# A change to a kernel

A Trainium2 kernel in Tile. Each change is traced through the code before it is run; then its result is given, and at the end why.

## The inputs

From the reference program:

~~~python
kernel_name = 'mk_adaln_d1_jaxref_r4_122d72'
_drawn_inputs = setup_inputs
def setup_inputs(seed: int=0):
    np.random.seed(seed)
    _w = jnp.asarray
    def _L0_attn_setup():
        import jax, jax.numpy as jnp
        import numpy as np
        EMBED_DIM = 256
        NUM_HEADS = 16
        DEPTH = 12
        HEAD_DIM = EMBED_DIM // NUM_HEADS // 2
        LAMBDA_INIT = float(0.8 - 0.6 * np.exp(-0.3 * DEPTH))
        B, T = (2, 512)
        key = jax.random.key(seed)
        ks = jax.random.split(key, 10)
        s = 0.02
        return {'query': jax.random.normal(ks[0], (B, T, EMBED_DIM), jnp.float32), 'Wq': jax.random.normal(ks[1], (EMBED_DIM, EMBED_DIM), jnp.float32) * s, 'Wk': jax.random.normal(ks[2], (EMBED_DIM, EMBED_DIM), jnp.float32) * s, 'Wv': jax.random.normal(ks[3], (EMBED_DIM, EMBED_DIM), jnp.float32) * s, 'Wo': jax.random.normal(ks[4], (EMBED_DIM, EMBED_DIM), jnp.float32) * s, 'lambda_q1': jax.random.normal(ks[5], (HEAD_DIM,), jnp.float32) * 0.1, 'lambda_k1': jax.random.normal(ks[6], (HEAD_DIM,), jnp.float32) * 0.1, 'lambda_q2': jax.random.normal(ks[7], (HEAD_DIM,), jnp.float32) * 0.1, 'lambda_k2': jax.random.normal(ks[8], (HEAD_DIM,), jnp.float32) * 0.1, 'subln_w': jnp.ones((2 * HEAD_DIM,), jnp.float32)}
    _L0_attn_in = _L0_attn_setup()
    def _L0_ffn_setup():
        import jax, jax.numpy as jnp
        import numpy as np
        B, T, D, E, H, K = (4, 512, 256, 8, 512, 2)
        key = jax.random.key(seed)
        k0, k1, k2, k3 = jax.random.split(key, 4)
        x = jax.random.normal(k0, (B, T, D), dtype=jnp.float32)
        router_w = jax.random.normal(k1, (E, D), dtype=jnp.float32) * D ** (-0.5)
        w1 = jax.random.normal(k2, (E, D, H), dtype=jnp.float32) * D ** (-0.5)
        w2 = jax.random.normal(k3, (E, H, D), dtype=jnp.float32) * H ** (-0.5)
        return {'x': x, 'router_w': router_w, 'w1': w1, 'w2': w2}
    _L0_ffn_in = _L0_ffn_setup()
    _L0_c = _w((lambda *s: np.random.randn(*s).astype(np.float32) * 0.05)(4, 256))
    _L0_wmod = _w((lambda *s: np.random.randn(*s).astype(np.float32) * 0.05)(256, 6 * 256) * 256 ** (-0.5))
    _d = {'L0_attn_query': _L0_attn_in['query'], 'L0_attn_Wq': _L0_attn_in['Wq'], 'L0_attn_Wk': _L0_attn_in['Wk'], 'L0_attn_Wv': _L0_attn_in['Wv'], 'L0_attn_Wo': _L0_attn_in['Wo'], 'L0_attn_lambda_q1': _L0_attn_in['lambda_q1'], 'L0_attn_lambda_k1': _L0_attn_in['lambda_k1'], 'L0_attn_lambda_q2': _L0_attn_in['lambda_q2'], 'L0_attn_lambda_k2': _L0_attn_in['lambda_k2'], 'L0_attn_subln_w': _L0_attn_in['subln_w'], 'L0_ffn_router_w': _L0_ffn_in['router_w'], 'L0_ffn_w1': _L0_ffn_in['w1'], 'L0_ffn_w2': _L0_ffn_in['w2'], 'L0_c': _L0_c, 'L0_wmod': _L0_wmod}
    _x0 = _d['L0_attn_query']
    _d['L0_attn_query'] = jax.random.normal(jax.random.fold_in(jax.random.key(seed), 1), (4, 1024, 256), dtype=_x0.dtype)
    del _x0
    return _d
def setup_inputs(seed=0):
    import zlib
    import numpy as np
    out = dict(_drawn_inputs(seed))
    spreads = {'L0_attn_subln_w': (1.0, 0.6)}
    factors = {'L0_attn_Wq': 2.776,
     'L0_attn_lambda_q1': 200.0,
     'L0_attn_lambda_k1': 8.0,
     'L0_attn_lambda_q2': 56.616,
     'L0_attn_lambda_k2': 54.752}
    for name, (base, spread) in spreads.items():
        noise = np.random.default_rng([zlib.crc32(name.encode()), seed]).standard_normal(out[name].shape)
        drawn = base * np.exp(spread * noise) if base else spread * noise
        out[name] = jnp.asarray(drawn.astype(out[name].dtype))
    for name, factor in factors.items():
        out[name] = (out[name] * factor).astype(out[name].dtype)
    return out
~~~

## The kernel

This version passes the check below. Parts that the changes do not touch are left out, as marked.

~~~python
import math
from contextlib import ExitStack, nullcontext
import concourse.bass as bass
import concourse.tile as tile
from concourse import mybir
from concourse.bass import ds
from concourse.masks import make_identity
from concourse._compat import with_exitstack
F32 = mybir.dt.float32
FR = mybir.dt.float32r
I32 = mybir.dt.int32
U32 = mybir.dt.uint32
# ... lines 13 to 16 left out
PSUM = bass.MemoryType.PSUM
DRAM = bass.MemoryType.DRAM
B, T, D = 4, 1024, 256
NT = B * T
NS, HD = 32, 8
NE, FF = 8, 512
SCALE = HD ** -0.5
LAMBDA_INIT = float(0.8 - 0.6 * math.exp(-0.3 * 12))
EPS = 1e-5
BOUND2 = 900.0
# ... lines 27 to 33 stand in the diff
    ctx: ExitStack,
    tc: tile.TileContext,
    x: bass.AP,
    wqT: bass.AP,
    wkT: bass.AP,
    wvT: bass.AP,
    woT: bass.AP,
    lam4: bass.AP,
    subln: bass.AP,
    rwT: bass.AP,
    w1: bass.AP,
    w2: bass.AP,
    cT: bass.AP,
    wmod: bass.AP,
    out: bass.AP,
    dbg=None,
# ... lines 50 to 57 stand in the diff
    ident = const.tile([128, 128], F32, name="ident")
    make_identity(nc, ident)
    iota_f = const.tile([128, 128], F32, name="iota_f")
    G.iota(iota_f, pattern=[[1, 128]], base=0, channel_multiplier=0,
           allow_small_or_imprecise_dtypes=True)
    part_f = const.tile([128, 1], F32, name="part_f")
    G.iota(part_f, pattern=[[0, 1]], base=0, channel_multiplier=1,
           allow_small_or_imprecise_dtypes=True)
    part8 = const.tile([128, 1], I32, name="part8")
    G.iota(part8, pattern=[[0, 1]], base=0, channel_multiplier=1)
    V.tensor_scalar(part8, part8, 3, None, ALU.arith_shift_right)
    part8f = const.tile([128, 1], F32, name="part8f")
    V.tensor_copy(part8f, part8)
    upper = const.tile([128, 128], F32, name="upper")
# ... lines 72 to 93 stand in the diff
    V.tensor_scalar(pi_[:, 1:2], pi_[:, 1:2], 5, 1, ALU.logical_shift_right, ALU.bitwise_and)
    pf_ = const.tile([128, 2], F32, name="pf_")
    V.tensor_copy(pf_, pi_)
    onr = const.tile([128, 2], F32, name="onr")
    for p in range(2):
        V.tensor_scalar(onr[:, p : p + 1], pf_[:, 1:2], float(p), None, ALU.is_equal)
        V.scalar_tensor_tensor(onr[:, p : p + 1], pf_[:, 0:1], 12.0, onr[:, p : p + 1],
                               ALU.is_equal, ALU.mult)
    QD = dram.tile([B * 8, 4, 32, T], F32, name="QD")
    KD = dram.tile([B * 8, 4, 24, T], F32, name="KD")
# ... lines 104 to 131 stand in the diff
        xt = p1.tile([128, 4, D], F32, name="xt", bufs=2)
# ... lines 133 to 138 stand in the diff
        xt = load_x(b, hf)
        st = p2.tile([128, 4, 6], F32, name="st")
        mv = p2.tile([128, 4, 2], F32, name="mv")
        for t in range(4):
            V.bn_stats(st[:, t, :], xt[:, t, :])
            V.bn_aggr(mv[:, t, :], st[:, t, :])
# ... lines 145 to 176 stand in the diff
                V.tensor_tensor(lo, ps, hi.bitcast(F32), ALU.subtract)
                dst = XD[b * 8 + 4 * c : b * 8 + 4 * c + 4].rearrange("g j r t -> (g j) r t")
                for n, src in enumerate((hi, lo, hi) if side else (hi, hi, lo)):
                    SY.dma_start(dst[:, 8 * n : 8 * n + 8, tk], src.bitcast(F32))
                sq = p2.tile([128, 512], FR, name="sq", bufs=4)
                G.tensor_tensor(sq, hi.bitcast(F32), hi.bitcast(F32), ALU.mult)
                sqs.append(sq)
                yield 1
            yield 1
            pn = mp.tile([32, 512], F32, name="m")
# ... lines 187 to 192 stand in the diff
        norms.append(b)
        if norms.count(b) == 2 and not act:
            add(later(shift, b), 2)
        if hold:
            yield "hold"
# ... lines 198 to 207 stand in the diff
            for t in range(2):
                o_ = vs[:, t, 0:272].rearrange("p (h c) -> p h c", c=17)[:, :, 0:16]
                i_ = ps[:, t].rearrange("p (h c) -> p h c", c=16)
                (S.copy if act and t else V.tensor_copy)(o_, i_)
            SY.dma_start(VD[b][:, k0 : k0 + 2, :], vs)
            yield 1
    def shift(b):
        qq = qqs[b]
        nm2 = p2.tile([32, 2], F32, name="nm2")
        V.tensor_reduce(nm2, nmax[:, :, b, :], AX.X, ALU.max)
        V.tensor_scalar(nm2, nm2, TINY, None, ALU.add)
        V.tensor_tensor(flg[:, b : b + 1], nm2[:, 0:1], nm2[:, 1:2], ALU.mult)
# ... lines 220 to 229 stand in the diff
            tk = slice(h * 512, h * 512 + 512)
            mhi = p2.tile([32, 512], FR, name="mhi")
            mlo = p2.tile([32, 512], FR, name="mlo")
            V.tensor_copy(mhi, qq[:, tk])
            V.tensor_tensor(mlo, qq[:, tk], mhi.bitcast(F32), ALU.subtract)
            for n, src in enumerate((mhi, mlo)):
                SY.dma_start(dst[:, 24 + n, tk], src.bitcast(F32))
    def set_flag(n, b0, b1, mp):
        f = p2.tile([32, B], F32, name="f")
        V.tensor_scalar(f[:, b0:b1], flg[:, b0:b1], BOUND2, None, ALU.is_le)
        V.tensor_scalar(f[:, b0:b1], f[:, b0:b1], -1.0, 1.0, ALU.mult, ALU.add)
        pf = mp.tile([1, B], F32, name="m")
        P.matmul(pf[:, b0:b1], ones[:32, 0:1], f[:, b0:b1], start=True, stop=True)
        ff = p2.tile([1, 1], F32, name="ff")
# ... lines 244 to 251 stand in the diff
    def load_q(qt, i, hf):
        SY.dma_start(qt.bitcast(F32), QD[i].rearrange("j r t -> (j r) t")[
            :, hf * 512 : hf * 512 + 512])
    def load_qk(u, g):
        b, hf = units[u]
        cur["k"] = kks[g % 2]
        load_k(cur["k"], b * 8 + g)
        cur["q"] = qk.tile([128, 512], FR, name="qt")
        load_q(cur["q"], b * 8 + g, hf)
        if hf == 0 and g == 0:
            for n in range(0, 8, 2):
                SY.dma_start(va[b % 2][:, n : n + 2, :], VD[b][:, n : n + 2, :])
    def exact_shift(n, b0, b1):
        load_qk(2 * b0, 0)
        flag = nc.values_load(flag_i[0:1, n : n + 1], min_val=0, max_val=NS)
        with tc.If(flag > 0):
            with tc.tile_pool(name=f"ex{n}", bufs=1) as ex:
                with tc.For_i(b0 * 8, b1 * 8) as i:
                    qe = ex.tile([128, T], FR, name="qe")
                    ke = ex.tile([128, T], FR, name="ke")
                    SY.dma_start(qe.bitcast(F32), QD[ds(i, 1)].rearrange("o j r t -> (o j r) t"))
                    for j in range(4):
                        SY.dma_start(ke.bitcast(F32)[32 * j : 32 * j + 24, :],
                                     KD[ds(i, 1)][:, j].rearrange("o r t -> (o r) t"))
                    mx = ex.tile([128, 4, 8], F32, name="mx")
                    for j in range(4):
                        for q in range(8):
                            ps = psS.tile([128, 2, 512], F32, name="s")
                            for h in range(2):
                                P.matmul(ps[:, h, :],
# ... lines 282 to 284 left out
                            V.tensor_reduce(mx[:, j, q : q + 1], ps, AX.XY, ALU.max)
                    pm = psM.tile([32, 128], F32, name="m")
                    P.transpose(pm, mx.rearrange("p j n -> p (j n)"), ident)
                    mn = ex.tile([32, 128], F32, name="mn")
                    V.tensor_scalar(mn, pm, -1.0, None, ALU.mult)
                    eh = ex.tile([32, 128], FR, name="eh")
                    el = ex.tile([32, 128], FR, name="el")
                    V.tensor_copy(eh, mn)
                    V.tensor_tensor(el, mn, eh.bitcast(F32), ALU.subtract)
                    for r, src in enumerate((eh, el)):
                        SY.dma_start(
                            QD[ds(i, 1)].rearrange("g j r (n q) -> (g j) r n q", q=128)[:, 24 + r],
                            src.bitcast(F32),
                        )
                load_q(cur["q"], b0 * 8, 0)
    with tc.tile_pool(name="su", bufs=1) as su, tc.tile_pool(
        name="bps", bufs=6, space=PSUM
    ) as bps, tc.tile_pool(name="sups", bufs=1, space=PSUM) as sps:
        ct = su.tile([128, 2, B], F32, name="ct")
        wm = su.tile([128, 2, 6 * D], F32, name="wm")
        S.dma_start(ct, cT.rearrange("(c p) b -> p c b", p=128))
        for c in range(2):
            S.dma_start(wm[:, c, 0:512], wmod[c * 128 : c * 128 + 128, 0:512])
        gens = [prep(0, hf, bps, 1, True) for hf in range(2)]
# ... lines 309 to 321 stand in the diff
        S.dma_start(sl, subln)
        si = su.tile([128, 2, B], F32, name="si")
        S.activation(si, ct, AF.Exp, scale=-1.0)
        V.tensor_scalar(si, si, 1.0, None, ALU.add)
        V.reciprocal(si, si)
        V.tensor_tensor(si, si, ct, ALU.mult)
        pc = sps.tile([128, 2, 2, B], F32, name="pc")
        for n, j in enumerate((1, 0)):
            for f in range(2):
                for c in range(2):
                    P.matmul(pc[:, n, f, :], wm[:, c, j * D + f * 128 : j * D + f * 128 + 128],
                             si[:, c, :], start=(c == 0), stop=(c == 1))
        V.tensor_scalar(modc[:, 0], pc[:, 0], 1.0, None, ALU.add)
        V.tensor_copy(modc[:, 1], pc[:, 1])
        def modulation_rows():
            rows = su.tile([B, 4, D], F32, name="rows")
            for h2 in range(2):
                pb = sps.tile([B, 2, D], F32, name="pb")
                for n in range(2):
                    j = (2, 4, 3, 5)[h2 * 2 + n]
                    for c in range(2):
                        P.matmul(pb[:, n, :], si[:, c, :], wm[:, c, j * D : j * D + D],
                                 start=(c == 0), stop=(c == 1))
                g_, o_, dst = pb[:, h2, :], pb[:, 1 - h2, :], rows[:, 3 * h2, :]
                sg = su.tile([B, D], F32, name="sg")
                V.tensor_scalar(sg, g_, 0.0, 2.0, ALU.is_ge, ALU.mult)
                V.tensor_scalar(sg, sg, -1.0, None, ALU.add)
                V.tensor_tensor(dst, g_, sg, ALU.mult)
                V.scalar_tensor_tensor(dst, dst, 0.25, sg, ALU.max, ALU.mult)
                V.tensor_scalar(rows[:, 1 + h2, :], o_, float(1 - h2), None, ALU.add)
            S.dma_start(mrows, rows)
            lp = su.tile([128, 2, HD], F32, name="lp")
            V.tensor_tensor(lp, lt[:, 0:2, :], lt[:, 2:4, :], ALU.mult)
            ls = su.tile([128, 2], F32, name="ls")
            V.tensor_reduce(ls, lp, AX.X, ALU.add)
            S.activation(ls, ls, AF.Exp)
            lam = su.tile([128, 1], F32, name="lam")
            V.tensor_tensor(lam, ls[:, 0:1], ls[:, 1:2], ALU.subtract)
            V.tensor_scalar(lam, lam, LAMBDA_INIT, -1.0, ALU.add, ALU.mult)
            V.memset(coef, 1.0)
            cv = coef.rearrange("p t (h s) -> p t h s", s=2)
# ... lines 363 to 368 stand in the diff
                if next(g_) == "hold":
                    live.remove(g_)
        shift(0)
        set_flag(0, 0, 1, bps)
        for g_ in gens:
            for _ in g_:
                pass
        last = P_last()
        with tc.issue_after(last):
            modulation_rows()
    psS = pool("psS", 3, PSUM)
    psO = pool("psO", 1, PSUM)
    psM = pool("psM", 1, PSUM)
    exact_shift(0, 0, 1)
    groups = []
    ugrp = {}
    u0 = 0
    for gi, nu in enumerate(GROUPS):
        nt = nu * 4
        NB = 2 * nt + NE - 1
        g = dict(units=range(u0, u0 + nu), nt=nt, NB=NB, i=gi, done=0, next=0, ready=False)
        g["h2d"] = dram.tile([nt * 128, D], F32, name=f"h2d{gi}")
        g["ysd"] = dram.tile([NB * 128, D], F32, name=f"ysd{gi}")
        for nm, shp, dt in (("oh", [128, nt, 2, NE], F32), ("rk", [128, nt, 2], F32),
                            ("wk", [128, nt, 2], F32), ("run", [128, NE], F32),
                            ("ids", [128, NB], I32), ("dst", [128, nt * 2], I32),
                            ("be", [128, NB], I32)):
            g[nm] = rt.tile(shp, dt, name=f"{nm}{gi}")
        V.memset(g["run"], 0.0)
        groups.append(g)
# ... lines 399 to 401 left out
    x2d = [dram.tile([512, D], F32, name=f"x2d{u}") for u in range(8)]
    def group_post(g, oe, U):
        yield 2
        pt = psM.tile([128, 4, 128], F32, name="m")
        for t in range(4):
            P.transpose(pt[:, t, :], oe[:, t * 128 : t * 128 + 128], ident)
        p4 = pt.rearrange("p t (j c) -> p t j c", c=32)
        rd = po2.tile([128, 4, 4], F32, name="rd")
        V.reciprocal(rd, p4[:, :, :, 16])
        V.tensor_tensor(rd, rd, coef, ALU.mult)
        tm = po2.tile([128, 4, 4, 16], F32, name="tm")
        V.tensor_tensor(tm, p4[:, :, :, 0:16], rd.unsqueeze(3).to_broadcast([128, 4, 4, 16]), ALU.mult)
        t5 = tm.rearrange("p t (h s) c -> p t h s c", s=2)
        for h in range(2):
            V.tensor_tensor(U[:, :, g * 32 + 16 * h : g * 32 + 16 * h + 16],
                            t5[:, :, h, 0, :], t5[:, :, h, 1, :], ALU.add)
        yield 1
    def unit_post(u, U, grp):
        b, hf = units[u]
# ... lines 421 to 427 stand in the diff
            return bc[:, n, :].unsqueeze(1).to_broadcast([128, 2, D])
        for tp in range(2):
            xr = po2.tile([128, 2, D], F32, name="xr")
            SY.dma_start(xr, x[r0 + tp * 256 : r0 + tp * 256 + 256, :].rearrange(
                "(t p) d -> p t d", p=128))
            Ut = U[:, tp * 2 : tp * 2 + 2, :]
            sq = po2.tile([128, 2, D], F32, name="usq", bufs=1)
            V.tensor_scalar(sq, Ut, -2e19, 2e19, ALU.max, ALU.min)
            V.scalar_tensor_tensor(sq, sq, 2.0 ** -16, sq, ALU.mult, ALU.mult)
            ss = po2.tile([128, 2, 16], F32, name="ss")
            V.tensor_reduce(ss, sq.rearrange("p t (h c) -> p t h c", c=16), AX.X, ALU.add)
            fin = po2.tile([128, 2, 16], F32, name="fin")
            V.tensor_scalar(fin, ss, SQ_MAX, None, ALU.is_le)
# ... lines 441 to 466 stand in the diff
            SY.dma_start(x2d[u][tp * 256 : tp * 256 + 256, :].rearrange("(t p) d -> p t d", p=128), x2)
            st = po2.tile([128, 2, 6], F32, name="st2")
            mv = po2.tile([128, 2, 2], F32, name="mv2")
            for t in range(2):
                V.bn_stats(st[:, t, :], x2[:, t, :])
                V.bn_aggr(mv[:, t, :], st[:, t, :])
# ... lines 473 to 480 stand in the diff
                                ALU.subtract, ALU.mult)
            V.tensor_tensor(h2, h2, bcast(1), ALU.mult)
            V.tensor_tensor(h2, h2, bcast(2), ALU.add)
            n = n0 + tp * 2
            SY.dma_start(grp["h2d"][n * 128 : n * 128 + 256, :].rearrange("(t p) d -> p t d", p=128), h2)
            yield 3
            pt = psM.tile([128, 2, 2, 128], F32, name="m")
            for t in range(2):
                for c in range(2):
                    P.transpose(pt[:, t, c, :], h2[:, t, c * 128 : c * 128 + 128], ident)
            hT = po2.tile([128, 2, 2, 128], F32, name="UT")
            V.tensor_copy(hT, pt)
            yield 2
            pr = psM.tile([128, 2, NE], F32, name="m")
            for t in range(2):
                for c in range(2):
                    P.matmul(pr[:, t, :], hT[:, t, c, :], rw_s[:, c, :],
                             start=(c == 0), stop=(c == 1))
            lg = po2.tile([128, 2, NE], F32, name="lg")
            V.tensor_copy(lg, pr)
            mx = po2.tile([128, 2, NE], F32, name="mx8")
            ix = po2.tile([128, 2, NE], U32, name="ix8")
            for t in range(2):
                V.max_with_indices(mx[:, t, :], ix[:, t, :], lg[:, t, :])
            dd = po2.tile([128, 2, 2], F32, name="dd")
            V.tensor_tensor(dd[:, :, 0], mx[:, :, 1], mx[:, :, 0], ALU.subtract)
            S.activation(dd[:, :, 1], dd[:, :, 0], AF.Exp)
            V.tensor_scalar(dd[:, :, 0], dd[:, :, 1], 1.0, None, ALU.add)
            wk = grp["wk"][:, n : n + 2, :]
            V.reciprocal(wk[:, :, 0], dd[:, :, 0])
# ... lines 511 to 536 left out
    def group_route(grp):
        nt, NB, gi = grp["nt"], grp["NB"], grp["i"]
# ... lines 539 to 554 left out
        V.tensor_copy(grp["dst"], db)
        di = rt.tile([128, n2], I32, name="di")
        bf = rt.tile([128, n2], F32, name="bf")
        V.tensor_scalar(di, grp["dst"], 7, None, ALU.arith_shift_right)
        V.tensor_copy(bf, di)
        V.scalar_tensor_tensor(db, bf, -128.0, db, ALU.mult, ALU.add)
        V.tensor_tensor(bm, cum.unsqueeze(1).to_broadcast([128, NB, NE]),
                        iota_f[:, 0:NB].unsqueeze(2).to_broadcast([128, NB, NE]), ALU.is_le)
        bs = rt.tile([128, NB], F32, name="bs")
        V.tensor_reduce(bs, bm, AX.X, ALU.add)
        V.tensor_scalar(bs, bs, float(NE - 1), None, ALU.min)
        V.tensor_copy(grp["be"], bs)
        yield 2
        pi = psM.tile([128, NB], F32, name="m")
        for n in range(nt):
            tid = rt.tile([128, 1], F32, name="tid", bufs=2)
            V.tensor_scalar(tid, part_f, 128.0 * n, None, ALU.add)
            for k in range(2):
                m = n * 2 + k
                oa = rt.tile([128, 128], F32, name="oa", bufs=2)
                ob = rt.tile([128, NB], F32, name="ob", bufs=2)
                V.tensor_scalar(oa, iota_f, db[:, m : m + 1], None, ALU.is_equal)
                V.tensor_scalar(ob, iota_f[:, 0:NB], bf[:, m : m + 1], tid, ALU.is_equal, ALU.mult)
                P.matmul(pi, oa, ob, start=(m == 0), stop=(m == n2 - 1))
        V.tensor_copy(grp["ids"], pi)
        grp["ready"] = True
        yield -1
    behind = []
    def gather(grp, i):
        xg = mo.tile([128, D], F32, name="xg", bufs=3)
# ... lines 585 to 629 stand in the diff
        SY.dma_start(grp["ysd"][i * 128 : i * 128 + 128, :], y)
        grp["done"] += 1
        yield 1
    def combine(grp):
        for u in grp["units"]:
            b = units[u][0]
            gb = mo.tile([128, D], F32, name="gb")
            SY.dma_start(gb, mrows[b : b + 1, 3, :].to_broadcast([128, D]))
            for t in range(4):
                n = (u - grp["units"][0]) * 4 + t
                ya = mo.tile([128, D], F32, name="ya")
                yb = mo.tile([128, D], F32, name="yb")
                xr = mo.tile([128, D], F32, name="xc")
                for k, y_ in enumerate((ya, yb)):
                    G.indirect_dma_start(
                        out=y_[:, :], out_offset=None, in_=grp["ysd"][:, :],
                        in_offset=bass.IndirectOffsetOnAxis(
                            ap=grp["dst"][:, 2 * n + k : 2 * n + k + 1], axis=0))
                SY.dma_start(xr, x2d[u][t * 128 : t * 128 + 128, :])
                V.tensor_scalar(ya, ya, grp["wk"][:, n, 0:1], None, ALU.mult)
                V.scalar_tensor_tensor(ya, yb, grp["wk"][:, n, 1:2], ya, ALU.mult, ALU.add)
                V.tensor_tensor(ya, ya, gb, ALU.mult)
                V.tensor_tensor(xr, xr, ya, ALU.add)
                SY.dma_start(out[u * 512 + t * 128 : u * 512 + t * 128 + 128, :], xr)
                yield -1
    def scores(u, g, kt):
# ... lines 656 to 659 left out
        qt, kk = cur["q"], cur["k"]
        ex = []
        for a in range(2):
            ps = psS.tile([128, 2, 512], F32, name="s")
            for jj in range(2):
                j = 2 * a + jj
                P.matmul(ps[:, jj, :], kk[jj][64 * a : 64 * a + KR, kt * 128 : kt * 128 + 128],
                         qt[64 * a : 64 * a + KR, :], start=True, stop=True)
            pe = pb_.tile([128, 2, 512], F32, name="pe")
            S.activation(pe, ps, AF.Exp)
            ex.append(pe)
        return ex
    def pv(u, g, kt, ex):
        b, hf = units[u]
        if kt == 0:
            cur["O"] = psO.tile([128, 512], F32, name="o")
        O = cur["O"]
        first = None
        for j in (2, 3, 0, 1):
            h = 2 * g + j // 2
            with tc.issue_after(first) if first is not None else nullcontext():
                mm = P.matmul(O[32 * j : 32 * j + 32, :], va[b % 2][:, kt, h * 17 : h * 17 + 32],
                              ex[j // 2][:, j % 2, :], start=(kt == 0), stop=(kt == 7),
                              skip_group_check=True)
            first = first or mm.ins
        cur["last"] = mm.ins
# ... lines 686 to 692 stand in the diff
            if g == 7:
                add(unit_post(u, cur["U"], grp), 1, 4)
    side = []
    def add(gen, prio, delay=0):
        side.append([prio, cur["si"] + delay, gen, False])
        side.sort(key=lambda e: e[0])
    def advance():
        bank, dry = 1, 2
        for ent in list(side):
            if ent[1] > cur["si"] or not (bank if ent[3] else dry):
                continue
            if ent[3]:
                bank -= 1
            else:
                dry -= 1
            d = next(ent[2], None)
            if d is None:
                side.remove(ent)
            else:
                ent[1], ent[3] = cur["si"] + abs(d), d > 0
    def run_steps(steps):
        pend = None
        for s in steps + [None]:
            ex = scores(*s) if s is not None else None
            if pend is not None:
                pv(*pend[0], pend[1])
                with tc.issue_after(cur["last"]):
                    advance()
                cur["si"] += 1
# ... lines 722 to 724 left out
    def chain(*gens):
        for g_ in gens:
            yield from g_
    def later(f, *a):
        yield f is set_flag and 1 or -1
        f(*a)
        yield -1
    for hf in range(2):
        add(chain(*[prep(b, hf, psM, 0) for b in range(1, B)]), 2)
    add(chain(*[later(pad_rows, b) for b in range(1, B)]), 3, 4)
    run_steps(steps_of([0, 1]))
    while any(e[0] == 2 for e in side):
        advance()
        cur["si"] += 1
    assert not any(e[0] == 2 for e in side)
    set_flag(1, 1, B, psM)
# ... lines 741 to 773 stand in the diff
    last = cur["last"]
    while n < len(todo) or live or side:
        advance()
        if combos and combos[0]["done"] == combos[0]["NB"]:
            add(combine(combos.pop(0)), 5)
        while len(got) < 2 and n + len(got) < len(todo) and todo[n + len(got)][0]["ready"]:
            got.append(gather(*todo[n + len(got)]))
        for gen in list(live):
            with tc.issue_after(last):
                if next(gen, None) is None:
                    live.remove(gen)
# ... lines 785 to 791 stand in the diff
            last = P_last()
            live.append(gen)
        cur["si"] += 1
def _layout(inputs):
    import numpy as np
    f = lambda n: np.asarray(inputs[n])
    lam = [f("L0_attn_lambda_" + n) for n in ("q1", "q2", "k1", "k2")]
    a = {
        "x": f("L0_attn_query").reshape(NT, D),
        "wqT": f("L0_attn_Wq").T,
        "wkT": f("L0_attn_Wk").T,
        "wvT": f("L0_attn_Wv").T,
        "woT": f("L0_attn_Wo").T,
        "lam4": np.stack(lam),
        "subln": np.tile(f("L0_attn_subln_w"), 8).reshape(128, 1),
        "rwT": f("L0_ffn_router_w").T,
        "w1": f("L0_ffn_w1"),
        "w2": f("L0_ffn_w2"),
        "cT": f("L0_c").T,
# ... lines 811 to 813 left out
def kernel(**inputs):
    import concourse.bacc as _bacc
    from concourse.bass_utils import run_bass_kernel_spmd as _run
    nc = _bacc.Bacc("TRN2", target_bir_lowering=False, num_devices=1)
    arrays = _layout(inputs)
    args = [
        nc.dram_tensor(n, a.shape, mybir.dt.from_np(a.dtype), kind="ExternalInput").ap()
# ... lines 821 to 827 left out
~~~

## The check

Each version is built for the chip and then run in the instruction-level simulator with its race detector on. The run must end, and the outputs must be finite and agree with the reference within bounds. A version can fail by a data race, a semaphore race, a deadlock, NaN or inf, wrong values, a read of memory that it has not written, or a refusal by the build. The simulator fills memory that was never written with NaN and refuses most reads of bytes that still belong to an earlier tile. Tile gives a tile its slot at its first write; tiles of one tag take their slots in the order in which the code first writes them, while other ready work may be reordered; a deadlock over slots is found when the kernel is built.

## Change 1, to the kernel above

~~~diff
--- before.py
+++ after.py
@@ -27,7 +27,7 @@
 TINY = 1e-30
 KR = 58
 SQ_MAX = 3.4028234663852886e38 * 2.0 ** -16
-GROUPS = [4, 3, 1]
+GROUPS = [7, 1]
 PB = 4
 @with_exitstack
 def kernel_body(
@@ -50,8 +50,10 @@
 ):
     nc = tc.nc
     V, S, G, P, SY = nc.vector, nc.scalar, nc.gpsimd, nc.tensor, nc.sync
-    def pool(name, bufs=1, space=None, st=ctx):
+    def pool(name, bufs=1, space=None, st=ctx, right=False):
         kw = {} if space is None else {"space": space}
+        if right:
+            kw["side"] = "right"
         return st.enter_context(tc.tile_pool(name=name, bufs=bufs, **kw))
     const = pool("const")
     dram = pool("dram", space=DRAM)
@@ -72,22 +74,23 @@
     V.tensor_scalar(upper, iota_f, part_f, None, ALU.is_gt)
     ones = const.tile([128, 128], F32, name="ones")
     V.memset(ones, 1.0)
-    mhalf = const.tile([128, 32], F32, name="mhalf")
-    V.memset(mhalf, -0.5)
     blk8 = const.tile([128, 2, 32], FR, name="blk8")
     for c in range(2):
         p8 = const.tile([128, 1], F32, name=f"p8_{c}")
         V.tensor_scalar(p8, part8f, 16.0 * c, None, ALU.add)
         V.tensor_scalar(blk8[:, c, :], iota_f[:, :32], p8, None, ALU.is_equal)
-    wo_s = const.tile([128, 2, D], F32, name="wo_s")
+    wo_h = const.tile([128, 2, D], FR, name="wo_h")
+    wo_l = const.tile([128, 2, D], FR, name="wo_l")
     rw_s = const.tile([128, 2, NE], F32, name="rw_s")
     modc = const.tile([128, 2, 2, B], F32, name="modc")
     coef = const.tile([128, 4, 4], F32, name="coef")
     nmax = const.tile([32, 2, B, 2], F32, name="nmax")
     flg = const.tile([32, B], F32, name="flg")
     flag_i = const.tile([1, 2], I32, name="flag_i")
-    va = [const.tile([128, 8, 287], F32, name=f"va{i}") for i in range(2)]
-    kks = [[const.tile([128, T], FR, name=f"kk{i}{p}") for p in range(2)] for i in range(2)]
+    att = ExitStack()
+    ac = pool("ac", st=att, right=True)
+    va = [ac.tile([128, 8, 287], F32, name=f"va{i}") for i in range(2)]
+    kks = [[ac.tile([128, T], FR, name=f"kk{i}{p}") for p in range(2)] for i in range(2)]
     pi_ = const.tile([128, 2], I32, name="pi_")
     G.iota(pi_, pattern=[[0, 2]], base=0, channel_multiplier=1)
     V.tensor_scalar(pi_[:, 0:1], pi_[:, 0:1], 31, 1, ALU.bitwise_and, ALU.logical_shift_right)
@@ -104,28 +107,43 @@
     VD = dram.tile([B, 128, 8, 287], F32, name="VD")
     mrows = dram.tile([B, 4, D], F32, name="mrows")
     po = pool("po", 2)
-    po2 = pool("po2", 2)
+    po2 = pool("po2", 1)
     rt = pool("rt", 1)
-    qk = pool("qk", 2)
-    pb_ = pool("pb", PB)
+    qk = pool("qk", 2, st=att, right=True)
+    pb_ = pool("pb", PB, st=att, right=True)
     prep_st = ExitStack()
     pw = pool("pw", st=prep_st)
-    wq_s = pw.tile([128, 2, D], F32, name="wq_s")
-    wk_s = pw.tile([128, 2, D], F32, name="wk_s")
-    wv_s = pw.tile([128, 2, D], F32, name="wv_s")
+    wqk = {}
+    for nm in ("q", "k", "v"):
+        for hl in "hl":
+            wqk[nm + hl] = pw.tile([128, 2, D], FR, name=f"w{nm}{hl}")
     vst = [pw.tile([128, 2, 287], F32, name=f"vst{i}") for i in range(2)]
     for t_ in vst:
         G.memset(t_, 1.0)
-    qqs = [pw.tile([32, T], F32, name=f"qq{b}") for b in range(B)]
-    zero_t = pw.tile([128, T], F32, name="zero_t")
+    qqs = {}
+    zero_t = pw.tile([128, 512], F32, name="zero_t")
     G.memset(zero_t, 0.0)
     for i in range(2):
         for p in range(2):
-            V.tensor_scalar(kks[i][p], zero_t, onr[:, p : p + 1], None, ALU.add)
+            for h in range(2):
+                V.tensor_scalar(kks[i][p][:, h * 512 : h * 512 + 512], zero_t, onr[:, p : p + 1],
+                                None, ALU.add)
     p1 = pool("p1", 1, st=prep_st)
     p2 = pool("p2", 2, st=prep_st)
     cur = {"nv": 0, "si": 0}
     units = [(b, h) for b in range(B) for h in range(2)]
+    def rsqrt(y, xx, pl, nm):
+        shp = list(xx.shape)
+        t = pl.tile(shp, F32, name=nm + "t")
+        xh = pl.tile(shp, F32, name=nm + "h")
+        yi = y.bitcast(I32)
+        V.tensor_scalar(yi, xx.bitcast(I32), 1, None, ALU.logical_shift_right)
+        V.tensor_scalar(yi, yi, -1.0, 1597463007.0, ALU.mult, ALU.add)
+        V.tensor_scalar(xh, xx, -0.5, None, ALU.mult)
+        for _ in range(3):
+            V.tensor_tensor(t, y, y, ALU.mult)
+            V.tensor_tensor(t, t, xh, ALU.mult)
+            V.scalar_tensor_tensor(y, t, 1.5, y, ALU.add, ALU.mult)
     def P_last():
         return next(i for i in reversed(nc.cur_bb.bb.instructions) if i.engine == PE)
     def load_x(b, hf):
@@ -133,6 +151,16 @@
         r0 = b * T + hf * 512
         SY.dma_start(xt, x[r0 : r0 + 512, :].rearrange("(t p) d -> p t d", p=128))
         return xt
+    def split(hi, lo, src, e1, e2):
+        (e1.copy if e1 is S else e1.tensor_copy)(hi, src)
+        e2.tensor_tensor(lo, src, hi.bitcast(F32), ALU.subtract)
+    def mm3(o, terms):
+        n = len(terms)
+        for i, (ah, al, bh, bl) in enumerate(terms):
+            P.matmul(o, ah, bh, start=(i == 0), stop=False)
+            P.matmul(o, ah, bl, start=False, stop=False)
+            mm = P.matmul(o, al, bh, start=False, stop=(i == n - 1))
+        return mm
     norms = []
     def prep(b, hf, mp, act, hold=False):
         tk = slice(hf * 512, hf * 512 + 512)
@@ -145,32 +173,35 @@
         ve = p2.tile([128, 4], F32, name="ve")
         V.tensor_scalar(ve, mv[:, :, 1], EPS, None, ALU.add)
         rs = p2.tile([128, 4], F32, name="rs")
-        G.tensor_tensor(rs, ve, mhalf[:, :4], ALU.pow)
-        yield -3
+        rsqrt(rs, ve, p2, "r1")
+        yield -1
         for t in range(4):
             V.tensor_scalar(xt[:, t, :], xt[:, t, :], mv[:, t, 0:1], rs[:, t : t + 1],
                             ALU.subtract, ALU.mult)
-        hT = p1.tile([128, 2, 512], F32, name="hT", bufs=2)
+        hH = p1.tile([128, 2, 512], FR, name="hH", bufs=2)
+        hL = p1.tile([128, 2, 512], FR, name="hL", bufs=2)
         yield 1
         for c in range(2):
             pt = mp.tile([128, 512], F32, name="m")
             for t in range(4):
                 P.transpose(pt[:, t * 128 : t * 128 + 128],
                             xt[:, t, c * 128 : c * 128 + 128], ident)
+            hT = p1.tile([128, 512], F32, name="hT", bufs=2)
             if act:
-                S.activation(hT[:, c, :], pt, AF.Identity, scale=modc[:, 0, c, b : b + 1],
+                S.activation(hT, pt, AF.Identity, scale=modc[:, 0, c, b : b + 1],
                              bias=modc[:, 1, c, b : b + 1])
             else:
-                V.tensor_scalar(hT[:, c, :], pt, modc[:, 0, c, b : b + 1],
+                V.tensor_scalar(hT, pt, modc[:, 0, c, b : b + 1],
                                 modc[:, 1, c, b : b + 1], ALU.mult, ALU.add)
+            split(hH[:, c, :], hL[:, c, :], hT, S if act else V, V if act else G)
             yield 1
-        for side, (w_, XD) in enumerate(((wq_s, QD), (wk_s, KD))):
+        for side, (nm, XD) in enumerate((("q", QD), ("k", KD))):
             sqs = []
             for c in range(2):
                 ps = mp.tile([128, 512], F32, name="m")
-                for e in range(2):
-                    P.matmul(ps, w_[:, e, c * 128 : c * 128 + 128], hT[:, e, :],
-                             start=(e == 0), stop=(e == 1))
+                mm3(ps, [(wqk[nm + "h"][:, e, c * 128 : c * 128 + 128],
+                          wqk[nm + "l"][:, e, c * 128 : c * 128 + 128],
+                          hH[:, e, :], hL[:, e, :]) for e in range(2)])
                 hi = p2.tile([128, 512], FR, name="hi", bufs=2)
                 lo = p2.tile([128, 512], FR, name="lo", bufs=2)
                 (S.copy if act else V.tensor_copy)(hi, ps)
@@ -187,6 +218,8 @@
             for c in range(2):
                 P.matmul(pn, blk8[:, c, :], sqs[c], start=(c == 0), stop=(c == 1))
             if side == 0:
+                if b not in qqs:
+                    qqs[b] = p1.tile([32, T], F32, name="qq", bufs=2)
                 V.tensor_copy(qqs[b][:, tk], pn)
             V.tensor_reduce(nmax[:, side, b, hf : hf + 1], pn, AX.X, ALU.max)
             yield 1
@@ -198,10 +231,9 @@
         for tp in range(2):
             ps = mp.tile([128, 2, D], F32, name="m")
             for t in range(2):
-                for e in range(2):
-                    P.matmul(ps[:, t, :],
-                             hT[:, e, (tp * 2 + t) * 128 : (tp * 2 + t) * 128 + 128],
-                             wv_s[:, e, :], start=(e == 0), stop=(e == 1))
+                cs = slice((tp * 2 + t) * 128, (tp * 2 + t) * 128 + 128)
+                mm3(ps[:, t, :], [(hH[:, e, cs], hL[:, e, cs], wqk["vh"][:, e, :], wqk["vl"][:, e, :])
+                                  for e in range(2)])
             k0 = hf * 4 + tp * 2
             vs = vst[cur["nv"] % 2]
             cur["nv"] += 1
@@ -220,10 +252,12 @@
         sr = p2.tile([32, 4], F32, name="sr")
         V.reciprocal(sr[:, 0:1], nm2[:, 0:1])
         V.tensor_tensor(sr[:, 1:2], sr[:, 0:1], nm2[:, 1:2], ALU.mult)
-        G.tensor_tensor(sr[:, 2:3], sr[:, 1:2], mhalf[:32, 0:1], ALU.pow)
-        V.reciprocal(sr[:, 3:4], sr[:, 2:3])
-        V.tensor_scalar(sr[:, 3:4], sr[:, 3:4], -0.51, None, ALU.mult)
-        V.scalar_tensor_tensor(sr[:, 2:3], sr[:, 2:3], -0.51, nm2[:, 1:2], ALU.mult, ALU.mult)
+        ri = sr[:, 2:3].bitcast(I32)
+        V.tensor_scalar(ri, sr[:, 1:2].bitcast(I32), 1, None, ALU.logical_shift_right)
+        V.tensor_scalar(ri, ri, 532487669.0, None, ALU.add)
+        V.reciprocal(sr[:, 0:1], sr[:, 2:3])
+        V.tensor_scalar(sr[:, 3:4], sr[:, 2:3], -0.52, None, ALU.mult)
+        V.scalar_tensor_tensor(sr[:, 2:3], sr[:, 0:1], -0.52, nm2[:, 1:2], ALU.mult, ALU.mult)
         V.tensor_scalar(qq, qq, sr[:, 3:4], sr[:, 2:3], ALU.mult, ALU.add)
         dst = QD[b * 8 : b * 8 + 8].rearrange("g j r t -> (g j) r t")
         for h in range(2):
@@ -244,8 +278,10 @@
         V.tensor_reduce(ff, pf[:, b0:b1], AX.X, ALU.max)
         V.tensor_copy(flag_i[:, n : n + 1], ff)
     def pad_rows(b):
-        SY.dma_start(QD[b * 8 : b * 8 + 8].rearrange("g j r t -> (g j) r t")[:, 26:32, :],
-                     zero_t[:32].unsqueeze(1).to_broadcast([32, 6, T]))
+        for h in range(2):
+            SY.dma_start(QD[b * 8 : b * 8 + 8].rearrange("g j r t -> (g j) r t")[
+                :, 26:32, h * 512 : h * 512 + 512],
+                zero_t[:32].unsqueeze(1).to_broadcast([32, 6, 512]))
     def load_k(kk, i):
         for j in range(4):
             SY.dma_start(kk[j % 2].bitcast(F32)[32 * j : 32 * j + 24, :], KD[i][j])
@@ -309,13 +345,17 @@
         for g_ in gens:
             next(g_)
         pad_rows(0)
+        wq_s, wk_s, wv_s = (su.tile([128, 2, D], F32, name=f"w{n}_s") for n in "qkv")
         for t_, a_ in ((wq_s, wqT), (wk_s, wkT), (wv_s, wvT)):
             S.dma_start(t_, a_.rearrange("(c p) f -> p c f", p=128))
         V.tensor_scalar(wq_s, wq_s, SCALE, None, ALU.mult)
+        for nm, t_ in (("q", wq_s), ("k", wk_s), ("v", wv_s)):
+            split(wqk[nm + "h"], wqk[nm + "l"], t_, V, V)
         for c in range(2):
             S.dma_start(wm[:, c, 512:], wmod[c * 128 : c * 128 + 128, 512:])
         lt = su.tile([128, 4, HD], F32, name="lt")
         S.dma_start(lt, lam4.unsqueeze(0).to_broadcast([128, 4, HD]))
+        wo_s = su.tile([128, 2, D], F32, name="wo_s")
         S.dma_start(wo_s, woT.rearrange("(c p) f -> p c f", p=128))
         S.dma_start(rw_s, rwT.rearrange("(c p) f -> p c f", p=128))
         sl = su.tile([128, 1], F32, name="sl")
@@ -363,6 +403,7 @@
             V.tensor_copy(cv[:, :, :, 1], lam.unsqueeze(2).to_broadcast([128, 4, 2]))
             V.tensor_scalar(sl, sl, 1.0 - LAMBDA_INIT, None, ALU.mult)
             V.tensor_scalar(wo_s, wo_s, sl, None, ALU.mult)
+            split(wo_h, wo_l, wo_s, V, V)
         live = list(gens)
         while live:
             for g_ in list(live):
@@ -421,7 +462,7 @@
         r0 = u * 512
         n0 = (u - grp["units"][0]) * 4
         if hf == 0:
-            cur["bc"] = po2.tile([128, 3, D], F32, name="bc", bufs=1)
+            cur["bc"] = po2.tile([128, 3, D], F32, name="bc")
             SY.dma_start(cur["bc"], mrows[b : b + 1, 0:3, :].to_broadcast([128, 3, D]))
         bc = cur["bc"]
         def bcast(n):
@@ -441,26 +482,26 @@
             V.tensor_scalar(ss, ss, SQ_MAX, 2.0 ** 16 / 16, ALU.min, ALU.mult)
             V.tensor_scalar(ss, ss, EPS, None, ALU.add)
             rr = po2.tile([128, 2, 16], F32, name="rr")
-            G.tensor_tensor(rr, ss, mhalf.rearrange("p (t h) -> p t h", t=2), ALU.pow)
-            G.tensor_tensor(rr, rr, fin, ALU.mult)
+            rsqrt(rr, ss, po2, "r2")
+            V.tensor_tensor(rr, rr, fin, ALU.mult)
             un = po2.tile([128, 2, D], F32, name="un")
-            G.tensor_tensor(un.rearrange("p t (h c) -> p (t h) c", c=16),
+            V.tensor_tensor(un.rearrange("p t (h c) -> p (t h) c", c=16),
                             Ut.rearrange("p t (h c) -> p (t h) c", c=16),
                             rr.rearrange("p t h -> p (t h)").unsqueeze(2).to_broadcast([128, 32, 16]),
                             ALU.mult)
-            yield 8
+            yield 3
             pt = psM.tile([128, 2, 2, 128], F32, name="m")
             for t in range(2):
                 for c in range(2):
                     P.transpose(pt[:, t, c, :], un[:, t, c * 128 : c * 128 + 128], ident)
-            UT = po2.tile([128, 2, 2, 128], F32, name="UT")
-            V.tensor_copy(UT, pt)
+            UH = po2.tile([128, 2, 2, 128], FR, name="UH")
+            UL = po2.tile([128, 2, 2, 128], FR, name="UL")
+            split(UH, UL, pt, V, V)
             yield 2
             pw_ = psM.tile([128, 2, D], F32, name="m")
             for t in range(2):
-                for c in range(2):
-                    P.matmul(pw_[:, t, :], UT[:, t, c, :], wo_s[:, c, :],
-                             start=(c == 0), stop=(c == 1))
+                mm3(pw_[:, t, :], [(UH[:, t, c, :], UL[:, t, c, :], wo_h[:, c, :], wo_l[:, c, :])
+                                   for c in range(2)])
             x2 = po2.tile([128, 2, D], F32, name="x2")
             V.tensor_tensor(x2, pw_, bcast(0), ALU.mult)
             V.tensor_tensor(x2, x2, xr, ALU.add)
@@ -473,8 +514,7 @@
             ve = po2.tile([128, 2], F32, name="ve2")
             V.tensor_scalar(ve, mv[:, :, 1], EPS, None, ALU.add)
             rs = po2.tile([128, 2], F32, name="rs2")
-            G.tensor_tensor(rs, ve, mhalf[:, :2], ALU.pow)
-            yield -3
+            rsqrt(rs, ve, po2, "r3")
             h2 = po2.tile([128, 2, D], F32, name="h2")
             for t in range(2):
                 V.tensor_scalar(h2[:, t, :], x2[:, t, :], mv[:, t, 0:1], rs[:, t : t + 1],
@@ -585,45 +625,34 @@
         G.indirect_dma_start(out=xg[:, :], out_offset=None, in_=grp["h2d"][:, :],
                              in_offset=bass.IndirectOffsetOnAxis(ap=grp["ids"][:, i : i + 1], axis=0))
         return xg
-    def moe_block(grp, i, late, xg=None):
-        if xg is None:
-            xg = gather(grp, i)
-            yield 3
+    def moe_block(grp, i, xg):
         with tc.issue_after(behind[-3]) if len(behind) > 2 else nullcontext():
             e = nc.values_load(grp["be"][0:1, i : i + 1], engines=[PE], min_val=0, max_val=NE - 1)
         pt = psM.tile([128, 2, 128], F32, name="m")
         for c in range(2):
             P.transpose(pt[:, c, :], xg[:, c * 128 : c * 128 + 128], ident)
-        xT = mo.tile([128, 2, 128], F32, name="xT")
-        V.tensor_copy(xT, pt)
+        xH = mo.tile([128, 2, 128], FR, name="xH")
+        xL = mo.tile([128, 2, 128], FR, name="xL")
+        split(xH, xL, pt, V, V)
         yield 1
-        if late:
-            bank = psS.tile([128, 2, 512], F32, name="s")
-        ph = bank[:, 0, :] if late else psM.tile([128, FF], F32, name="m")
-        for c in range(2):
-            P.matmul(ph, xT[:, c, :], w1_s[:, ds(e * 1024 + c * FF, FF)],
-                     start=(c == 0), stop=(c == 1))
+        bank = psS.tile([128, 2, 512], F32, name="s")
+        ph = bank[:, 0, :]
+        mm3(ph, [(xH[:, c, :], xL[:, c, :], w1h[:, ds(e * 1024 + c * FF, FF)],
+                  w1l[:, ds(e * 1024 + c * FF, FF)]) for c in range(2)])
         r1 = mo.tile([128, FF], F32, name="r1")
-        V.tensor_scalar(r1, ph, 0.0, None, ALU.max)
-        if not late:
-            r2 = mo.tile([128, FF], F32, name="r2")
-            G.tensor_tensor(r2, r1, r1, ALU.mult)
-            r1 = r2
-        yield 3
-        pt = (bank[:, 1, :] if late else psM.tile([128, FF], F32, name="m")).rearrange(
-            "p (c x) -> p c x", c=4)
+        S.activation(r1, ph, AF.Relu)
+        S.activation(r1, r1, AF.Square)
+        yield 1
+        pt = bank[:, 1, :].rearrange("p (c x) -> p c x", c=4)
         for c in range(4):
             P.transpose(pt[:, c, :], r1[:, c * 128 : c * 128 + 128], ident)
-        hT = mo.tile([128, 4, 128], F32, name="hTm")
-        if late:
-            S.activation(hT, pt, AF.Square)
-        else:
-            V.tensor_copy(hT, pt)
+        hH = mo.tile([128, 4, 128], FR, name="hHm")
+        hL = mo.tile([128, 4, 128], FR, name="hLm")
+        split(hH, hL, pt, S, V)
         yield 1
-        py = psO.tile([128, 512], F32, name="o")[:, 0:D] if late else psM.tile([128, D], F32, name="m")
-        for c in range(4):
-            mm = P.matmul(py, hT[:, c, :], w2_s[:, ds(e * 1024 + c * D, D)],
-                          start=(c == 0), stop=(c == 3))
+        py = psO.tile([128, 512], F32, name="o")[:, 0:D]
+        mm = mm3(py, [(hH[:, c, :], hL[:, c, :], w2h[:, ds(e * 1024 + c * D, D)],
+                       w2l[:, ds(e * 1024 + c * D, D)]) for c in range(4)])
         behind.append(mm.ins)
         y = mo.tile([128, D], F32, name="y")
         V.tensor_copy(y, py)
@@ -686,7 +715,7 @@
         if kt == 7:
             if g == 0:
                 cur["U"] = po.tile([128, 4, D], F32, name="U")
-            oe = po2.tile([128, 512], F32, name="oe")
+            oe = po2.tile([128, 512], F32, name="oe", bufs=2)
             V.tensor_copy(oe, O)
             grp = ugrp[u]
             add(group_post(g, oe, cur["U"]), 0)
@@ -741,33 +770,37 @@
     prep_st.close()
     exact_shift(1, 1, B)
     wp = pool("wp")
-    w1_s = wp.tile([128, NE * 2 * FF], F32, name="w1_s")
-    w2_s = wp.tile([128, NE * 4 * D], F32, name="w2_s")
-    mo = pool("mo", 2)
-    def load_w(e):
-        SY.dma_start(w1_s[:, e * 1024 : e * 1024 + 1024].rearrange("p (c f) -> p c f", c=2),
-                     w1[e].rearrange("(c p) f -> p c f", p=128))
-        SY.dma_start(w2_s[:, e * 1024 : e * 1024 + 1024].rearrange("p (c f) -> p c f", c=4),
-                     w2[e].rearrange("(c p) f -> p c f", p=128))
-        yield 2
-    def early():
-        while not groups[0]["ready"]:
-            yield -1
-        g = groups[0]
-        while g["next"] < g["NB"] and not cur["late"]:
-            g["next"] += 1
-            yield from moe_block(g, g["next"] - 1, False)
-    cur["late"] = False
-    add(chain(*[load_w(e) for e in range(NE)]), 3)
-    for _ in range(2):
-        add(early(), 4)
+    w1h = wp.tile([128, NE * 1024], FR, name="w1h")
+    w1l = wp.tile([128, NE * 1024], FR, name="w1l")
+    w2h = wp.tile([128, NE * 1024], FR, name="w2h")
+    w2d = dram.tile([128, NE * 1024], F32, name="w2d")
+    cv = pool("cv", 1, st=att)
+    def load_w(e, h):
+        o = slice(e * 1024 + h * 512, e * 1024 + h * 512 + 512)
+        t1 = cv.tile([128, 512], F32, name="t1")
+        SY.dma_start(t1, w1[e][h * 128 : h * 128 + 128, :])
+        t2 = cv.tile([128, 512], F32, name="t2")
+        SY.dma_start(t2.rearrange("p (c f) -> p c f", c=2),
+                     w2[e][h * 256 : h * 256 + 256, :].rearrange("(c p) f -> p c f", p=128))
+        yield -3
+        split(w1h[:, o], w1l[:, o], t1, V, G)
+        yield -2
+        tl = cv.tile([128, 512], FR, name="tl")
+        split(w2h[:, o], tl, t2, V, G)
+        SY.dma_start(w2d[:, o], tl.bitcast(F32))
+        yield -2
+    add(chain(*[load_w(e, h) for e in range(NE) for h in range(2)]), 3)
     run_steps(steps_of(range(2, 8)))
-    cur["late"] = True
+    att.close()
+    w2p = pool("w2p", right=True)
+    w2l = w2p.tile([128, NE * 1024], FR, name="w2l")
+    for n in range(8):
+        SY.dma_start(w2l.bitcast(F32)[:, n * 1024 : n * 1024 + 1024], w2d[:, n * 1024 : n * 1024 + 1024])
+    mo = pool("mo", 2, right=True)
     def blocks():
         for g in groups:
-            while g["next"] < g["NB"]:
-                g["next"] += 1
-                yield g, g["next"] - 1
+            for i in range(g["NB"]):
+                yield g, i
     todo = list(blocks())
     combos = [g for g in groups]
     got, live, n = [], [], 0
@@ -785,7 +818,7 @@
                     continue
             last = P_last()
         if got and (not live or True):
-            gen = moe_block(*todo[n], True, got.pop(0))
+            gen = moe_block(*todo[n], got.pop(0))
             n += 1
             with tc.issue_after(last):
                 next(gen)
~~~

### Trace

1. The diff, hunk by hunk.
 - `GROUPS = [7, 1]`: nt 28 and 4, NB 63 and 15.
 - `pool(..., right=False)`: passes `side="right"`.
 - const: `mhalf` goes; `wo_h`/`wo_l` (FR) arrive; `va`, `kks` move to `ac` on the stack `att`.
 - pools: `po2` bufs 2 to 1; `qk`, `pb_` on `att`; six split weights; `qqs` becomes a dict; `zero_t` is 512 wide; `rsqrt` is new.
 - `split`, `mm3`: three FR products replace one F32 product.
 - `prep`: `rsqrt`, `yield -3` to `yield -1`, `hH`/`hL`; `qq` becomes a `p1` tag with `bufs=2`.
 - `shift`: bit-level square root; 0.51 to 0.52.
 - `pad_rows`: two halves.
 - setup: raw weights in `su`, then split.
 - `unit_post`: `rsqrt`, split `UH`/`UL`.
 - `moe_block`: only the late form, banks from `psS`/`psO`.
 - `oe` gets `bufs=2`.
 - tail: `load_w` splits through `cv`; `w2l` goes by DRAM `w2d`; `mo` on the right; `early` goes.

2. Is `rsqrt` sound? The shift works on raw bits. `V.tensor_scalar(yi, yi, -1.0, 1597463007.0, ...)` is fp32 arithmetic on an int32 of about 5e8, rounded to some tens of units, which only perturbs the seed. The loop multiplies y by 1.5 - 0.5·x·y² three times. At the largest `ss`, FLT_MAX/16 = 2.1e37, y² is 4.7e-38, still normal. Closed.

3. Does `shift` keep its meaning? Column 3 was -0.51·sqrt(r) and is now -0.52·s; column 2 was -0.51·nk/sqrt(r) and is now -0.52·nk/s, with s near sqrt(r). For any s, q·s + nk/s is at least 2·sqrt(q·nk), so the bound holds. Column 0 is read before it is overwritten. Closed.

4. Operand rules. `split(..., V if act else G)` has GpSimd read `hT`, an SBUF tile, and write `hL`, also SBUF. The splits straight from PSUM (`UH`, `xH`, `hHm`) use V or S. The Trainium skill's PSUM page bars GpSimd from PSUM, and no new line breaks that. `mm3` starts on the first product and stops on the last of 3n. Closed.

5. Who writes the new weights? `split(wqk[...])` is traced in `su` after the weight DMAs and before the `live` loop resumes the `prep` generators. Those had only one `next`, up to the `yield -1`. `wo_h` and `wo_l` are written in `modulation_rows`, before any `unit_post`. Closed.

6. `qq` has two slots for four batches. When does each tile stop being used? It is made by `if b not in qqs: qqs[b] = p1.tile([32, T], F32, name="qq", bufs=2)` in whichever half comes first, written by both halves, and last used in `shift(b)`, which is added only at `norms.count(b) == 2`. `qqs[0]` is finished by `shift(0)` in setup. So `qqs[1]` and `qqs[2]` can live together, while `qqs[3]` needs one of them to have gone through both halves and `shift`. The question is whether both halves of batch 1 are written in code before the first half of batch 3.

7. The order comes from `advance`, which is printed whole. The two chains are added hf 0 first, both at priority 2, and the sort is stable. Each call has `bank, dry = 1, 2`. A `yield 1` makes the next segment a bank one and due at si+1.
 - si=0: hf0 and hf1 each use a dry turn and stop at `yield -1`, due at 1.
 - si=1: both use dry, normalise, and stop at `yield 1`, due at 2.
 - si=2: hf0 takes the only bank turn and is due at 3. hf1 finds bank 0 and is skipped.
 - si=3: hf0 is due again, stands first, and takes the bank; hf1 is skipped again.
 This repeats for every `yield 1` of hf0. When `group_post` takes the bank at priority 0, both chains wait.

8. When does hf1 advance? Only when hf0 is not asking for the bank. Within `prep` that is the step after `yield -1`: hf0 spends a dry turn and hf1 gets one bank segment; then hf0 is at `yield 1` again. The earlier `yield -3` gave about three such turns per batch.
 After its normalisation a `prep` needs two transpose segments, then per side two product segments, one to the second `yield 1`, and one for the norm matmul. hf0 passes prep(1), giving hf1 one turn on entering prep(2) (the c=0 transposes) and one on entering prep(3) (c=1). Dry competition from a new `group_post` takes one of two dry turns, so it does not hold hf0 back; `unit_post` of unit 0 is added only at about step 63, while hf0 needs roughly 13 bank turns per batch at about six per eight steps and so enters prep(3) near step 36.
 So hf0 reaches `V.tensor_copy(qqs[b][:, tk], pn)` for b=3 with hf1 still before its first `q` product of batch 1. `norms.count(1)` is 1 and `shift(1)` does not exist yet.

9. Could the scheduler pull hf1's work ahead of that copy? At the copy, one `qq` slot belongs to `qqs[1]` and the other to `qqs[2]`; both still have writers in hf1 and readers in their `shift` later in the code. The copy reads `pn`, a tile of tag "m" in `psM = pool("psM", 1, PSUM)`, one slot. `pn` cannot be released until the copy runs.
 hf1's remaining segments of batch 1 begin with `ps = mp.tile([128, 512], F32, name="m")`, first written after this `pn` in code order, hence after it in slot order. The cycle is: copy into `qqs[3]` waits for the slot of `qqs[1]` or `qqs[2]`; either needs hf1's copies; these need a later "m" tile; that needs `pn` released; that needs the copy. Reordering of ready work does not help, since none of these is ready. The former `qqs` had one tile per batch in `pw`, so the same lopsided order cost nothing there.

10. Do the other two-slot `p1` tags suffer alike? For `xt`, `hH`, `hL`, hf1 holds one slot and hf0 reuses the other, each batch's own tile being finished by its own half. `hT` is consumed in its own segment. Only `qq` spans the two halves.

11. Space in setup, in bytes: right side 55232; `pw` 18944; `p1` 36864; `p2` 25344; `po` 8192; `po2` about 25700; const about 7000; `su` 25952. This gives about 203230. The visible `rt` tiles add about 5820, for some 209050 against about 208 KiB. Further `rt` and `po2` tiles may stand in the left-out routing lines, so the total cannot be formed and a refusal for space stays possible only.

12. Later places. `att.close()` follows the last `run_steps`, and `w2l` is loaded from `w2d`, whose 16 slices `load_w` writes at priority 3. Steps 2..7 give 384 turns, ample for 16 slices of three segments, so each slice is written before its read in code. `moe_block` takes ph and pt from the two halves of one `psS` tile, and the first `w2l` use is after its DMA. These close.

13. Weighing. The `qq` cycle follows from printed lines alone on every schedule: two slots, a one-slot "m" tag, and a side queue that lets hf0 run two batches ahead. The tight SBUF total is a lesser possibility resting on unseen lines. The forecast is a slot deadlock, found when the kernel is built.

Verdict before the run: it deadlocks (chance of passing: 6 in 100).

### Result

The version deadlocked.

~~~text
DeadlockException: Deadlock detected!
Tile xr_3082 (needed by I-3083, InstDMACopy from kernel.py::472) is waiting for a slot of tag 'xr' (without tag= or offset=, a tile's tag is its name) of pool 'po2' (bufs=1); all of that tag's slots are held by xr_2574.
Tile tid_12125 (needed by I-12126, InstTensorScalarPtr from kernel.py::611) is waiting for a slot of tag 'tid' (without tag= or offset=, a tile's tag is its name) of pool 'rt' (bufs=2); all of that tag's slots are held by tid_12101, tid_12113.
Tile t1_4632 (needed by I-4633, InstDMACopy from kernel.py::781) is waiting for a slot of tag 't1' (without tag= or offset=, a tile's tag is its name) of pool 'cv' (bufs=1); all of that tag's slots are held by t1_4465.
Tile t2_4634 (needed by I-4635, InstDMACopy from kernel.py::783) is waiting for a slot of tag 't2' (without tag= or offset=, a tile's tag is its name) of pool 'cv' (bufs=1); all of that tag's slots are held by t2_4467.
Tile bc_5934 (needed by I-5935, InstDMACopy from kernel.py::466) is waiting for a slot of tag 'bc' (without tag= or offset=, a tile's tag is its name) of pool 'po2' (bufs=1); all of that tag's slots are held by bc_2572.
Tile xt_3615 (needed by I-3616, InstDMACopy from kernel.py::152) is waiting for a slot of tag 'xt' (without tag= or offset=, a tile's tag is its name) of pool 'p1' (bufs=2); all of that tag's slots are held by xt_2663, xt_885.
Tile qq_2034 (needed by I-2035, InstTensorCopy from kernel.py::223) is waiting for a slot of tag 'qq' (without tag= or offset=, a tile's tag is its name) of pool 'p1' (bufs=2); all of that tag's slots are held by qq_1088, qq_1532.
Tile m_2051 (needed by I-2052, InstMatmult from kernel.py::160) is waiting for a slot of tag 'm' (without tag= or offset=, a tile's tag is its name) of pool 'psM' (bufs=1); all of that tag's slots are held by m_2031.
[cut]
~~~

## Trying a fix

Steps 6 to 9 found it: qq_2034 is `qqs[3]`, its slots are held by qq_1088 and qq_1532, and m_2051 waits for m_2031, the `pn`. Batch 3 must wait for both halves of batch 1; a third `qq` tile would exceed step 11's remaining space.

~~~diff
--- before.py
+++ after.py
@@ -164,4 +164,6 @@
     norms = []
     def prep(b, hf, mp, act, hold=False):
+        while b > 2 and norms.count(b - 2) < 2:
+            yield -1
         tk = slice(hf * 512, hf * 512 + 512)
         xt = load_x(b, hf)
~~~

While hf0 waits it asks only for a dry turn, so hf1 gets the bank and finishes batch 1. Then `qqs[3]` is written after both halves of `qqs[1]`, and `shift(1)` needs no "m" tile, so a slot comes free. No space is added. The wait may push preparation into the drain loop, which handles it. The other waiting tags look like consequences; the remaining risks are a hidden fault in the tail and tight SBUF. Chance of passing: 77 in 100.

The patched version passed the check.

The passing run confirms the gate and the space; it was not made on a chip. The patch cures the fault. It gives up, from the load on, the overlap of hf0's batch 3 with the part of hf1's batch 1 that comes before `norms.append(b)`. A gate just before `pn` would likely hold back less. Against "hf1 gets the bank", posts at priorities 0 and 1 come first. "would exceed step 11's remaining space" rests on a total that is an estimate.

## Why change 1 failed

The rule, from the check section and the message: a tile waits for a free slot of its tag, and tiles of one tag take slots in code order. A write that has to release a one-slot tag may therefore not wait for work that takes that tag later in the code. Before the change, `pw` held one `qq` tile per batch, so no copy waited for an older batch.

On a chip. The build stops while the instructions are being ordered, so no program exists and nothing reaches a chip.

The trace in hindsight. Steps 6 to 9 decided it: two `qq` slots, the uneven bank turns and the one-slot "m" tag.

Step 7 holds on recount. Step 8 is false in "giving hf1 one turn on entering prep(2) (the c=0 transposes) and one on entering prep(3) (c=1)". With eight steps to a group, `group_post` is added at step 7 and takes the bank at steps 9 and 10, then 17 and 18, and so on. The thirteenth bank turn of hf0, which enters prep(2), falls on step 16, so at step 17 the bank goes to `group_post` and hf1 gets nothing. hf0 enters prep(3) at step 35, and hf1 gets its one turn, the c=0 transposes, at step 36.

Step 9 is therefore false in saying that the remaining segments of hf1 begin with `ps`: they begin with the c=1 transposes. These take an "m" tile too, so the cycle stands. `xt_885`, still held in the message, fits this recount.

Step 10's "Only `qq` spans the two halves" holds for the `p1` tags.

The pass settles step 11's space doubt for the patched version, which adds no tile. Step 11 rested on left-out routing lines.

To carry over. When per-batch tiles become a rotating tag, check in the generator scheduler's order that each old tile's last use is written before the new tile's first write. A last use written later is safe only if nothing that it needs waits for that write, such as a tile of a one-slot PSUM tag that the write must release, or if another slot of the tag comes free.
